# # Final layer normalisation of the second layer: statistics and affine step redistributed over the vector, scalar and pool engines

A Trainium2 kernel in raw Bass, reviewed for correctness before it was run.

## The reference

~~~python
import numpy as np
import jax
import jax.numpy as jnp
def _softmax(x, axis=-1):
    return jax.nn.softmax(x, axis=axis)
def _gelu(x):
    return jax.nn.gelu(x, approximate=True)
def _silu(x):
    return jax.nn.silu(x)
def _sigmoid(x):
    return jax.nn.sigmoid(x)
def _layernorm(x, axis=-1, eps=1e-05):
    m = jnp.mean(x, axis=axis, keepdims=True)
    v = jnp.var(x, axis=axis, keepdims=True)
    return (x - m) / jnp.sqrt(v + eps)
def _scatter_add(tgt, idx, src, axis=0):
    return tgt.at[idx].add(src)
def _segment_sum(src, seg, n):
    return jax.ops.segment_sum(src, seg, n)
kernel_name = 'mk_gnn_preln_d2_gnn_r8_1e8d78'
def setup_inputs(seed: int=0):
    np.random.seed(seed)
    _w = jnp.asarray
    def _rec_inputs():
        import jax
        import jax.numpy as jnp
        _gk = jax.random.key(seed)
        x = -0.0001126 + 1 * jax.random.normal(jax.random.fold_in(_gk, 1), (3750, 256), jnp.float32)
        src = jax.random.randint(jax.random.fold_in(_gk, 2), (120000,), 0, 3750, jnp.int32)
        dst = jnp.minimum((3750 * jax.random.uniform(jax.random.fold_in(_gk, 3), (120000,)) ** 2.0).astype(jnp.int32), 29999)
        _o = jnp.argsort(dst, stable=True)
        src = src[_o]
        dst = dst[_o]
        edge_type_8 = jax.random.randint(jax.random.fold_in(_gk, 12), (120000,), 0, 8, jnp.int32)
        return (x, src, dst, edge_type_8)
    x, src, dst, edge_type_8 = _rec_inputs()
    def _L0_gnn_setup():
        import jax, jax.numpy as jnp
        import numpy as np
        N_NODES = 3750
        N_EDGES = 60000
        IN_FEAT = 256
        OUT_FEAT = 256
        N_RELS = 8
        N_HEADS = 4
        HEAD_DIM = OUT_FEAT // N_HEADS
        LEAKY_SLOPE = 0.2
        key = jax.random.key(seed)
        ks = jax.random.split(key, 8)
        inputs = jax.random.normal(ks[0], (N_NODES, IN_FEAT), dtype=jnp.float32)
        conv_weights = jax.random.normal(ks[1], (N_RELS, N_HEADS, IN_FEAT, HEAD_DIM), dtype=jnp.float32) * (1.0 / np.sqrt(IN_FEAT))
        attn_l = jax.random.normal(ks[2], (N_RELS, N_HEADS, HEAD_DIM), dtype=jnp.float32) * 0.1
        attn_r = jax.random.normal(ks[3], (N_RELS, N_HEADS, HEAD_DIM), dtype=jnp.float32) * 0.1
        h_bias = jax.random.normal(ks[4], (OUT_FEAT,), dtype=jnp.float32) * 0.02
        edge_src = jax.random.randint(ks[5], (N_EDGES,), 0, N_NODES, dtype=jnp.int32)
        edge_dst = jax.random.randint(ks[6], (N_EDGES,), 0, N_NODES, dtype=jnp.int32)
        edge_type = jax.random.randint(ks[7], (N_EDGES,), 0, N_RELS, dtype=jnp.int32)
        return {'inputs': inputs, 'conv_weights': conv_weights, 'attn_l': attn_l, 'attn_r': attn_r, 'h_bias': h_bias, 'edge_src': edge_src, 'edge_dst': edge_dst, 'edge_type': edge_type}
    _L0_gnn_all = _L0_gnn_setup()
    _L0_gnn_in = {k: v for k, v in _L0_gnn_all.items() if k in ('conv_weights', 'attn_l', 'attn_r', 'h_bias')}
    del _L0_gnn_all
    def _L1_gnn_setup():
        import jax, jax.numpy as jnp
        import numpy as np
        N_NODES = 2500
        N_EDGES = 80000
        D = 256
        N_RELS = 8
        N_BASES = 4
        LN_EPS = 1e-05
        key = jax.random.key(seed)
        ks = jax.random.split(key, 8)
        node_feats = jax.random.normal(ks[0], (N_NODES, D), dtype=jnp.float32)
        src = jax.random.randint(ks[1], (N_EDGES,), 0, N_NODES, dtype=jnp.int32)
        dst = jax.random.randint(ks[2], (N_EDGES,), 0, N_NODES, dtype=jnp.int32)
        edge_types = jax.random.randint(ks[3], (N_EDGES,), 0, N_RELS, dtype=jnp.int32)
        basis = jax.random.normal(ks[4], (N_BASES, D, D), dtype=jnp.float32) * (1.0 / np.sqrt(D))
        comp = jax.random.normal(ks[5], (N_RELS, N_BASES), dtype=jnp.float32) * (1.0 / np.sqrt(N_BASES))
        loop_w = jax.random.normal(ks[6], (D, D), dtype=jnp.float32) * (1.0 / np.sqrt(D))
        h_bias = jnp.zeros((D,), dtype=jnp.float32)
        ln_gamma = jnp.ones((D,), dtype=jnp.float32)
        ln_beta = jnp.zeros((D,), dtype=jnp.float32)
        return {'node_feats': node_feats, 'src': src, 'dst': dst, 'edge_types': edge_types, 'basis': basis, 'comp': comp, 'loop_w': loop_w, 'h_bias': h_bias, 'ln_gamma': ln_gamma, 'ln_beta': ln_beta}
    _L1_gnn_all = _L1_gnn_setup()
    _L1_gnn_in = {k: v for k, v in _L1_gnn_all.items() if k in ('basis', 'comp', 'loop_w', 'h_bias', 'ln_gamma', 'ln_beta')}
    del _L1_gnn_all
    return {'x': x, 'src': src, 'dst': dst, 'edge_type_8': edge_type_8, 'L0_gnn_conv_weights': _L0_gnn_in['conv_weights'], 'L0_gnn_attn_l': _L0_gnn_in['attn_l'], 'L0_gnn_attn_r': _L0_gnn_in['attn_r'], 'L0_gnn_h_bias': _L0_gnn_in['h_bias'], 'L1_gnn_basis': _L1_gnn_in['basis'], 'L1_gnn_comp': _L1_gnn_in['comp'], 'L1_gnn_loop_w': _L1_gnn_in['loop_w'], 'L1_gnn_h_bias': _L1_gnn_in['h_bias'], 'L1_gnn_ln_gamma': _L1_gnn_in['ln_gamma'], 'L1_gnn_ln_beta': _L1_gnn_in['ln_beta']}
def reference(x, src, dst, edge_type_8, L0_gnn_conv_weights, L0_gnn_attn_l, L0_gnn_attn_r, L0_gnn_h_bias, L1_gnn_basis, L1_gnn_comp, L1_gnn_loop_w, L1_gnn_h_bias, L1_gnn_ln_gamma, L1_gnn_ln_beta):
    import jax
    import jax.numpy as jnp
    def _L0_gnn_ref(inputs, conv_weights, attn_l, attn_r, h_bias, edge_src, edge_dst, edge_type):
        import jax, jax.numpy as jnp
        import numpy as np
        N_NODES = 3750
        N_EDGES = 60000
        IN_FEAT = 256
        OUT_FEAT = 256
        N_RELS = 8
        N_HEADS = 4
        HEAD_DIM = OUT_FEAT // N_HEADS
        LEAKY_SLOPE = 0.2
        feat_all = jnp.einsum('ni,rhid->rnhd', inputs, conv_weights)
        feat_src_e = feat_all[edge_type, edge_src]
        feat_dst_e = feat_all[edge_type, edge_dst]
        el = jnp.sum(feat_src_e * attn_l[edge_type], axis=-1)
        er = jnp.sum(feat_dst_e * attn_r[edge_type], axis=-1)
        e = jax.nn.leaky_relu(el + er, negative_slope=LEAKY_SLOPE)
        m = jax.ops.segment_max(e, edge_dst, num_segments=N_NODES)
        ex = jnp.exp(e - m[edge_dst])
        denom = jax.ops.segment_sum(ex, edge_dst, num_segments=N_NODES)
        alpha = ex / denom[edge_dst]
        h = jax.ops.segment_sum(alpha[..., None] * feat_src_e, edge_dst, num_segments=N_NODES)
        h = h.reshape(N_NODES, OUT_FEAT) + h_bias
        return h
    def _L1_gnn_ref(node_feats, src, dst, edge_types, basis, comp, loop_w, h_bias, ln_gamma, ln_beta):
        import jax, jax.numpy as jnp
        import numpy as np
        N_NODES = 2500
        N_EDGES = 80000
        D = 256
        N_RELS = 8
        N_BASES = 4
        LN_EPS = 1e-05
        W = jnp.einsum('rb,bio->rio', comp, basis)
        h_all = jnp.einsum('ni,rio->nro', node_feats, W)
        msgs = h_all[src, edge_types]
        agg = jax.ops.segment_sum(msgs, dst, num_segments=node_feats.shape[0])
        rgcn_out = agg + node_feats @ loop_w + h_bias
        h = jax.nn.gelu(rgcn_out + node_feats, approximate=False)
        mu = jnp.mean(h, axis=-1, keepdims=True)
        var = jnp.mean(jnp.square(h - mu), axis=-1, keepdims=True)
        return (h - mu) * jax.lax.rsqrt(var + LN_EPS) * ln_gamma + ln_beta
    h = jnp.maximum(_layernorm(x, axis=-1), 0.0)
    x = x + _L0_gnn_ref(h, L0_gnn_conv_weights, L0_gnn_attn_l, L0_gnn_attn_r, L0_gnn_h_bias, src, dst, edge_type_8)
    h = jnp.maximum(_layernorm(x, axis=-1), 0.0)
    x = x + _L1_gnn_ref(h, src, dst, edge_type_8, L1_gnn_basis, L1_gnn_comp, L1_gnn_loop_w, L1_gnn_h_bias, L1_gnn_ln_gamma, L1_gnn_ln_beta)
    return x
_drawn_inputs = setup_inputs
def setup_inputs(seed=0):
    import zlib
    import numpy as np
    out = dict(_drawn_inputs(seed))
    spreads = {'L1_gnn_h_bias': (0.0, 0.455), 'L1_gnn_ln_gamma': (1.0, 0.2), 'L1_gnn_ln_beta': (0.0, 0.1)}
    factors = {'L0_gnn_h_bias': 2.68}
    for name, (base, spread) in spreads.items():
        noise = np.random.default_rng([zlib.crc32(name.encode()), seed]).standard_normal(out[name].shape)
        drawn = base * np.exp(spread * noise) if base else spread * noise
        out[name] = jnp.asarray(drawn.astype(out[name].dtype))
    for name, factor in factors.items():
        out[name] = (out[name] * factor).astype(out[name].dtype)
    return out
~~~

## The kernel before

This version passed the check below.

Parts that the change does not touch are left out, as marked.

~~~python
from contextlib import ExitStack
import concourse.bass as bass
import numpy as np
from concourse import mybir
N, E, D, NREL, NH, HD = 3750, 120000, 256, 8, 4, 64
NB = 30
TAIL = N - (NB - 1) * 128
PAIRS = (E + NB * 255) // 256
CH = 2 * PAIRS
G = 32
GROUPS = [(k, min(G, CH - k)) for k in range(0, CH, G)]
KT = -(-CH // 128)
ER, EC = 125, 960
EP = E + 128
ROW0 = D + NH
FAR = 1048576.0
NEG = -1e30
CUT = 1e31
BIG = float(2.0**100)
F32, I32, BF16, FR = mybir.dt.float32, mybir.dt.int32, mybir.dt.bfloat16, mybir.dt.float32r
UPPER = -4096
ALU = mybir.AluOpType
ACT = mybir.ActivationFunctionType
AX = mybir.AxisListType.X
VE, SE = mybir.EngineType.DVE, mybir.EngineType.Activation
def program(nc, x, src, dst, et, w0, al, ar, hb0, basis, comp, loopw, hb1, gam, bet, out):
    tab0 = nc.dram_tensor("tab0", [NB * 128 * NREL, ROW0], F32).ap()
    tab1 = nc.dram_tensor("tab1", [NB * 128 * NREL, D], F32).ap()
    w1d = nc.dram_tensor("w1d", [128, 18 * 256], F32).ap()
    sdst = nc.dram_tensor("sdst", [EP, 1], F32).ap()
    skey = nc.dram_tensor("skey", [EP, 1], F32).ap()
    okey = nc.dram_tensor("okey", [E], F32).ap()
    place = nc.dram_tensor("place", [N, 1], F32).ap()
    dlt = nc.dram_tensor("dlt", [KT * 128, 128], BF16).ap()
    typ = nc.dram_tensor("typ", [KT * 128, 128], BF16).ap()
    qd = nc.dram_tensor("qd", [KT * 128, 127], F32).ap()
    maskd = nc.dram_tensor("maskd", [6, KT, 4, 4, G], F32).ap()
    rtot = nc.dram_tensor("rtot", [ER], F32).ap()
    ctx = ExitStack()
    with ctx:
        def sb(name, shape, dt=F32):
            return ctx.enter_context(nc.sbuf_tensor(name, shape, dt))
        def sem(name):
            return ctx.enter_context(nc.semaphore(name))
        def over(name, shape, dt, at):
            return nc.alloc_sbuf_tensor_at(name, shape, dt, offset=at)[tuple(slice(None) for _ in shape)]
        X = sb("X", [128, NB, D])
        acc_at = nc.sbuf_base
        ACC = sb("ACC", [128, NB * ROW0])
        z_at = nc.sbuf_base
        Z = sb("Z", [128, 2 * G * ROW0])
        FE = Z[:, :].rearrange("p (s k f) -> p s k f", s=2, f=ROW0)
        ST = Z[:, 0:2 * NREL * ROW0].rearrange("p (s r f) -> p s r f", s=2, f=ROW0)
        z0 = 2 * NREL * ROW0
        W0 = Z[:, z0:z0 + 4096].rearrange("p (c n) -> p c n", c=2)
        BAS = Z[:, z0 + 4096:z0 + 6144].rearrange("p (c b o) -> p c b o", c=2, b=4)
        PRD = Z[:, z0 + 6144:z0 + 8192]
        OHZ = sb("OHZ", [128, 2 * G * 128])
        OH = OHZ[:, :].rearrange("p (s k d) -> p s k d", s=2, d=128)
        W1 = OHZ[:, 0:4608].rearrange("p (c n) -> p c n", c=2)
        ERB = ACC[:, 6656:6656 + NB * 32]
        DLB = OHZ[:, G * 128:].bitcast(BF16).rearrange("p (s k e) -> p s k e", s=2, e=128)
        ALR = (OHZ[:, 4800:6848], Z[:, z0 + 4096:z0 + 6144])
        DN, SN, TN, KN, JN = (OHZ[0:ER, EC * i:EC * (i + 1)] for i in range(5))
        TK = OHZ[:, 4800:5824].rearrange("p (t e) -> p t e", e=128)
        TL = OHZ[:, 5824:6848].rearrange("p (t e) -> p t e", e=128)
        H = OHZ[:, 6848:7360].rearrange("p (s f) -> p s f", s=2)
        MR = OHZ[0:48, 7360:7872].rearrange("p (g h k) -> p g h k", g=4, h=4)
        ER3 = sb("ER3", [128, 3, NB * 32], BF16)
        idb = sb("idb", [128, 128], BF16)
        DL = sb("DL", [128, KT * 128], BF16)
        KI = sb("KI", [128, KT * 128], I32)
        TD = sb("TD", [128, KT, 128])
        TY = TD[:, :, :].rearrange("p t e -> p (t e)").bitcast(BF16).rearrange("p (s c) -> p s c", s=2)
        iob = sb("iob", [128, 128])
        IDX = sb("IDX", [128, 130])
# ... lines 77 to 83 left out
        WH = (over("wh0", [128, 2, 2048], FR, acc_at), over("wh1", [128, 2, 2304], FR, z_at + 4 * z0))
        WX = (over("wx0", [128, 2, 2048], FR, z_at + 4 * z0 + 32768), over("wx1", [128, 2, 2304], FR, z_at + 4 * z0 + 18432))
        HX = (over("hx0", [128, 2, 2, 256], FR, acc_at + 16384), over("hx1", [128, 2, 2, 256], FR, z_at + 4 * z0 + 36864))
        HM = [t[:, a:a + 512].rearrange("p (s f) -> p s f", s=2) for t, a in ((ACC, 5120), (OHZ, 5632))]
        MT = (ACC[:, 5632:7680], OHZ[:, 4608:5632])
        st6 = sb("st6", [128, NB, 6])
        mv = sb("mv", [128, NB, 2])
        ve = sb("ve", [128, NB])
        sd = sb("sd", [128, NB])
        rs = sb("rs", [128, NB])
        nmr = sb("nmr", [128, NB])
        dn4 = sb("dn4", [128, 2, 4])
        rc4 = sb("rc4", [128, 2, 4])
        H0 = sb("H0", [128, 2, D])
        io30 = sb("io30", [128, NB])
        kid = sb("kid", [128, KT])
        cnp = sb("cnp", [128, 32])
        stt = sb("stt", [128, NB + 1])
        nbf = sb("nbf", [128, NB])
        nbi = sb("nbi", [128, NB], I32)
        nch = sb("nch", [128, NB])
        inc = sb("inc", [128, NB])
        zer = sb("zer", [128, NB])
        bse = sb("bse", [128, NB])
        t830 = sb("t830", [128, KT, NB])
        bk = sb("bk", [128, KT])
        lo = sb("lo", [128, KT])
# ... lines 111 to 116 left out
        ERM = sb("ERM", [128, 1024])
        TLB = ERM[:, 0:512].bitcast(BF16).rearrange("p (t e) -> p t e", e=128)
        TYB = ERM[:, 512:1024].bitcast(BF16).rearrange("p (t e) -> p t e", e=128)
        ERG = sb("ERG", [128, G // 2, 96], BF16)
        TI = OHZ[:, 1920:2944].bitcast(I32).rearrange("p (t e) -> p t e", e=128)
# ... lines 122 to 125 left out
        EV = sb("EV", [128, G * 4])
        E2 = sb("E2", [128, G * 4])
        QQ = sb("QQ", [128, 129])
        FW = sb("FW", [128, 128])
        BW = sb("BW", [128, 128])
        MX = sb("MX", [128, 128])
        ZR = sb("ZR", [128, 128])
        EX = sb("EX", [128, 128])
        PK = sb("PK", [128, 2])
        RV = sb("RV", [1, 2, 128])
        MK = sb("MK", [1, 6, 128])
        MA = sb("MA", [128, 6, KT])
        MB = sb("MB", [128, 4, KT])
        MC = sb("MC", [128, 2, KT])
        sf = sb("sf", [1, 128])
        tb = sb("tb", [1, 128])
        CF = sb("CF", [1, 2, 128])
        CC = sb("CC", [128, 2])
# ... lines 144 to 155 left out
        PB = [ctx.enter_context(nc.psum_tensor(f"PB{i}", [128, 512], F32)) for i in range(8)]
# ... lines 157 to 159 left out
        def sort_if_needed(e):
# ... lines 161 to 179 left out
            def piece(i, second):
# ... lines 181 to 201 left out
                e.indirect_dma_start(place, bass.IndirectOffsetOnAxis(ap=qn[:, 0:1], axis=0), new, None,
                                     bounds_check=N - 1, oob_is_err=False).then_inc(q_s[second], 16)
                if second:
                    link(e.tensor_tensor(pos, cnt, rank, ALU.add))
# ... lines 206 to 246 left out
        s_wm, s_wh, s_wx, s_fm, s_fr = (sem(f"s_{n}") for n in ("wm", "wh", "wx", "fm", "fr"))
        s_h, s_tr, s_hm, s_hi, s_lo = (sem(f"s_{n}") for n in ("h", "tr", "hm", "hi", "lo"))
        s_mm, s_e0, s_ev, s_tl = (sem(f"s_{n}") for n in ("mm", "e0", "ev", "tl"))
        s_key, s_pad, s_minus, s_cn, s_cs, s_flag = (sem(f"s_{n}") for n in ("key", "pad", "minus", "cn", "cs", "flag"))
        s_off, s_bkc, s_bt, s_blk, s_loc, s_pt, s_kt = (sem(f"s_{n}") for n in ("off", "bkc", "bt", "blk", "loc", "pt", "kt"))
        s_m, s_w1p, s_er, s_dp, s_nx, s_mt, s_mr = (sem(f"s_{n}") for n in ("m", "w1p", "er", "dp", "nx", "mt", "mr"))
        s_tu, s_sc, s_ty, s_es, s_oh, s_pick, s_eg = (sem(f"s_{n}") for n in ("tu", "sc", "ty", "es", "oh", "pick", "eg"))
        s_e2, s_et, s_pk, s_row, s_rv, s_cf, s_cc = (sem(f"s_{n}") for n in ("e2", "et", "pk", "row", "rv", "cf", "cc"))
        s_z, s_fx, s_mx, s_zr, s_xr, s_wt, s_fm1, s_ff, s_ef = (
            sem(f"s_{n}") for n in ("z", "fx", "mx", "zr", "xr", "wt", "fm1", "ff", "ef"))
        s_sr, s_pair, s_add, s_acc, s_o1, s_ge, s_id, s_ap, s_pl = (
            sem(f"s_{n}") for n in ("sr", "pair", "add", "acc", "o1", "ge", "id", "ap", "pl"))
        o_dve, o_act, o_pool = (sem(f"o_{n}") for n in ("dve", "act", "pool"))
        d_x = [sem(f"d_x{i}") for i in range(4)]
        d_e = [sem(f"d_e{i}") for i in range(4)]
        d_w = [sem(f"d_w{i}") for i in range(2)]
        d_a = [sem(f"d_a{i}") for i in range(2)]
        d_m = [sem(f"d_m{i}") for i in range(5)]
        d_b = [sem(f"d_b{i}") for i in range(2)]
        d_key = [sem(f"d_key{i}") for i in range(5)]
        d_lw = [sem(f"d_lw{i}") for i in range(2)]
        d_w1 = [sem(f"d_w1{i}") for i in range(2)]
        d_off = sem("d_off")
        d_dlt, d_qd, d_mk = (sem(f"d_{n}") for n in ("dlt", "qd", "mk"))
        d_tab = [sem(f"d_tab{i}") for i in range(2)]
# ... lines 272 to 278 left out
        NG = len(GROUPS)
        full = (NB - 1) * 128
        XS = ((0, 6), (6, 14), (14, NB - 1))
        NORMS = [(0, 6)] + [(a, a + 3) for a in range(6, NB, 3)]
        NPAIR = CH // 2
        FIN = 10
# ... lines 285 to 289 left out
            return GROUPS[g][0] // 2 + q
        def quarters(g):
            return -(-GROUPS[g][1] // 8)
        def batch_no(g, c):
            return 4 * g + c // 8
        def scored(g, half):
            return 2 * g + half + 1
        def landed(layer, g, k):
            if layer == 0:
                return d_fe[g % 2][0], sum(16 * GROUPS[i][1] for i in range(g % 2, g + 1, 2))
            before = sum(16 * GROUPS[i][1] for i in range(g % 2, NG, 2)) if k == 0 else 0
            return d_fe[g % 2][k], before + sum(16 * max(0, min(8, GROUPS[i][1] - 8 * k)) for i in range(g % 2, g + 1, 2))
        class Order:
            def __init__(self, own):
                self.own, self.count, self.past = own, {}, []
            def of(self, s=None):
                s = s or self.own
                self.count[s.num] = n = self.count.get(s.num, 0) + 1
                self.past = [(s, n), *self.past[:1]]
                return s, 1
            def last(self, k=1):
                return self.past[k - 1]
        def head_rows(n):
            return (lambda t: t.rearrange("p (h k) -> p h k", h=4),
                    lambda t: t.rearrange("p (h k) -> p h k", h=4)[:, :, 0],
# ... lines 315 to 322 left out
        def _(sp):
# ... lines 324 to 412 left out
                for g in range(NG):
                    if g + 1 < NG:
                        sp.wait_ge(s_z, g + 1)
                        load_masks(g + 1)
                        sp.wait_ge(s_mx, g + 1)
                        load_steps(g + 1)
                    if g + 2 < NG:
                        sp.wait_ge(s_sc, 2 * g + 2)
                        load_targets(g + 2)
                        sp.wait_ge(s_ty, 2 * g + 2)
                        load_types(g + 2)
            for b in range(4, NB - 1, 5):
                sp.wait_ge(s_ap, (b + 2) // 2)
                sp.wait_ge(s_pl, (b + 1) // 2)
                if b < NB - 1:
                    sp.dma_start(out[(b - 4) * 128:(b + 1) * 128, :].rearrange("(b p) f -> p b f", p=128),
                                 X[:, b - 4:b + 1, :]).then_inc(d_out, 16)
            sp.wait_ge(s_ap, NB // 2)
            sp.wait_ge(s_pl, NB // 2)
            sp.dma_start(out[25 * 128:full, :].rearrange("(b p) f -> p b f", p=128), X[:, 25:NB - 1, :]).then_inc(d_out, 16)
            sp.dma_start(out[full:N, :], X[0:TAIL, NB - 1, :]).then_inc(d_out, 16)
            sp.wait_ge(d_out, 7 * 16)
        @block.gpsimd
        def _(pool):
            o = Order(o_pool)
            pool.memset(IDX[:, :], 0.0).then_inc(*o.of())
            pool.memset(MX[:, :], 0.0).then_inc(*o.of())
            pool.memset(ZR[:, :], 0.0).then_inc(*o.of())
            pool.memset(ones[:, :], 1.0).then_inc(*o.of())
            pool.memset(zer[:, :], 0.0).then_inc(*o.of())
            pool.memset(QQ[:, :], 0.0).then_inc(*o.of())
            pool.memset(sp4[:, :], 0.0).then_inc(*o.of())
            pool.memset(cnp[:, :], 0.0).then_inc(*o.of())
            pool.iota(iob[:, :], [[1, 128]], base=0, channel_multiplier=0,
                      allow_small_or_imprecise_dtypes=True).then_inc(*o.of())
            pool.iota(io30[:, :], [[1, NB]], base=0, channel_multiplier=0,
                      allow_small_or_imprecise_dtypes=True).then_inc(*o.of())
            pool.iota(key16[:, :], [[32, 4], [1, 4]], base=0, channel_multiplier=0,
                      allow_small_or_imprecise_dtypes=True).then_inc(*o.of())
            pool.iota(kid[:, :], [[128, KT]], base=0, channel_multiplier=1,
                      allow_small_or_imprecise_dtypes=True).then_inc(*o.of())
            pool.wait_ge(*o.last())
            pool.affine_select(out=ident[:, :], in_=ident[:, :], compare_op=ALU.not_equal, fill=1.0,
# ... lines 456 to 506 left out
            pool.wait_ge(s_kt, KT)
            for i in range(2):
                pool.wait_ge(d_tab[i], 16 * NB // 2)
                pool.wait_ge(d_w1[i], 16)
            for g in range(NG):
                fetch(0, g, tab0, ROW0)
            pool.wait_ge(s_mm, 10 * NB)
            pool.wait_ge(s_ev, 6 * NB)
            for i in range(2):
                pool.wait_ge(d_tab[i], 16 * NB)
            for g in range(NG):
                fetch(1, g, tab1, D)
            for b in range(1, NB, 2):
                a, r = ACC[:, ROW0 * b:ROW0 * b + D], X[:, b, :]
                pool.wait_ge(s_id, b // 2 + 1)
                pool.tensor_tensor(a, a, rows[:, 2, :], ALU.mult).then_inc(*o.of())
                pool.wait_ge(*o.last())
                pool.tensor_tensor(r, r, a, ALU.add).then_inc(*o.of(s_pl))
        @block.vector
        def _(dv):
            o = Order(o_dve)
            dv.memset(X[:, NB - 1, :], 0.0).then_inc(*o.of(s_zero))
            dv.memset(nxi[:, :], 1 << 20).then_inc(*o.of(s_zero))
            dv.wait_ge(s_const, 1)
            dv.tensor_copy(idb[:, :], ident[:, :]).then_inc(*o.of())
            dv.tensor_copy(pid[:, 0:1], kid[:, 0:1]).then_inc(*o.of())
            dv.wait_ge(*o.last())
            dv.tensor_scalar(pid[:, 1:2], pid[:, 0:1], 28, 2, ALU.bitwise_and, ALU.logical_shift_right).then_inc(*o.of())
            dv.wait_ge(*o.last())
            dv.tensor_scalar(pid[:, 0:1], pid[:, 0:1], 99, None, ALU.bitwise_and).then_inc(*o.of())
# ... lines 537 to 539 left out
            dv.tensor_scalar(pick[:, :], key16[:, :], own[:, 0:1], None, ALU.is_equal).then_inc(*o.of(s_pick))
            def norm_scale(a, b, no):
                dv.wait_ge(*o.last())
                dv.tensor_scalar(ve[:, a:b], mv[:, a:b, 1], 1e-5, None, ALU.add).then_inc(*o.of(s_ve))
                dv.wait_ge(s_sd, no)
                dv.reciprocal(rs[:, a:b], sd[:, a:b]).then_inc(*o.of())
                dv.wait_ge(*o.last())
                dv.scalar_tensor_tensor(nmr[:, a:b], mv[:, a:b, 0], -1.0, rs[:, a:b], ALU.mult,
                                        ALU.mult).then_inc(*o.of(s_nm))
            def first_norm(i):
                a, b = NORMS[i]
                for k in range(a, b):
# ... lines 552 to 554 left out
                    dv.wait_ge(*o.last())
                    dv.bn_aggr(mv[:, k, :], st6[:, k, :]).then_inc(*o.of())
                norm_scale(a, b, i + 1)
            def split(raw, rest, tmp):
                dv.wait_ge(*o.last())
                dv.tensor_scalar(tmp.bitcast(I32), raw.bitcast(I32), UPPER, None, ALU.bitwise_and).then_inc(*o.of(s_wm))
                dv.wait_ge(*o.last())
                dv.tensor_tensor(rest, raw, tmp, ALU.subtract).then_inc(*o.of(s_wx))
            def flat(t):
                return t.rearrange("p c n -> p (c n)")
            def remainder(layer, b):
# ... lines 566 to 575 left out
                dv.wait_ge(*o.last())
                dv.tensor_tensor(HX[layer][:, 1, s, :], t, HM[layer][:, s, :], ALU.subtract).then_inc(*o.of(s_lo))
            def fold():
                for i in range(8):
# ... lines 580 to 592 left out
            def edge_counts():
# ... lines 594 to 625 left out
                for b in range(1, NB):
                    dv.wait_ge(*o.last())
                    dv.tensor_scalar(TN, JN, 128.0 * b, 0.0, ALU.is_lt, ALU.add,
                                     accum_out=cnp[0:ER, b:b + 1]).then_inc(*o.of())
                    if b % 2 == 0:
                        yield
# ... lines 632 to 634 left out
                dv.scalar_tensor_tensor(TN[:, 0:EC - 1], JN[:, 0:EC - 1], 0.0, JN[:, 1:EC], ALU.add, ALU.is_gt,
                                        accum_out=cnp[0:ER, 30:31]).then_inc(*o.of())
                dv.wait_ge(*o.last())
                dv.tensor_tensor(cnp[0:ER, 31:32], JN[:, EC - 1:EC], nxt[:, :], ALU.is_gt).then_inc(*o.of(s_cn))
# ... lines 639 to 646 left out
                dv.scalar_tensor_tensor(nbf[:, :], stt[:, 1:NB + 1], 255.0, stt[:, 0:NB], ALU.add,
                                        ALU.subtract).then_inc(*o.of())
                dv.wait_ge(*o.last())
                dv.tensor_copy(nbi[:, :], nbf[:, :]).then_inc(*o.of())
# ... lines 651 to 656 left out
                dv.wait_ge(*o.last())
                dv.tensor_tensor(bse[:, :], inc[:, :], nch[:, :], ALU.subtract).then_inc(*o.of())
                dv.wait_ge(*o.last())
                dv.scalar_tensor_tensor(bse[:, :], bse[:, :], -128.0, stt[:, 0:NB], ALU.mult, ALU.add).then_inc(*o.of())
# ... lines 661 to 696 left out
                dv.tensor_tensor(TL[:, :, :], TD[:, :, :], lo[:, :].unsqueeze(2).to_broadcast([128, KT, 128]),
                                 ALU.subtract).then_inc(*o.of(s_loc))
                dv.wait_ge(*o.last())
                dv.tensor_copy(TLB[:, :, :], TL[:, :, :]).then_inc(*o.of(s_loc))
# ... lines 701 to 712 left out
            def masks():
# ... lines 714 to 739 left out
                dv.wait_ge(*o.last())
                dv.tensor_scalar(MA[:, 0:2, :], MA[:, 0:2, :], 1.0, CUT, ALU.subtract, ALU.mult).then_inc(*o.of())
                dv.wait_ge(*o.last())
                dv.tensor_scalar(gr, gr, 1.0, CUT, ALU.subtract, ALU.mult).then_inc(*o.of())
                dv.wait_ge(*o.last())
                dv.tensor_scalar(mf, co, 1.0, CUT, ALU.subtract, ALU.mult).then_inc(*o.of())
                dv.wait_ge(*o.last())
                dv.tensor_scalar(mb, cn, 1.0, CUT, ALU.subtract, ALU.mult).then_inc(*o.of(s_m))
                dv.wait_ge(s_mt, 1)
                dv.tensor_copy(MR, PB[5][0:48, 384:512].rearrange("p (g k) -> p g k", g=4).unsqueeze(2)
                               .to_broadcast([48, 4, 4, G])).then_inc(*o.of(s_mr))
            def last_columns(layer, b):
# ... lines 752 to 759 left out
                else:
                    a = ACC[:, ROW0 * b:ROW0 * b + D]
                    dv.tensor_tensor(a, PB[4][:, 0:D], H[:, s, :], ALU.add).then_inc(*o.of())
                    dv.wait_ge(*o.last())
                    dv.tensor_tensor(a, a, rows[:, 1, :], ALU.add).then_inc(*o.of(s_tl))
            first_norm(0)
            remainder(0, 0)
# ... lines 767 to 791 left out
            for i in range(3):
                dv.wait_ge(*o.last())
                dv.tensor_copy(ER3[:, i, :], ERB).then_inc(*o.of(s_er if i == 2 else None))
                if i < 2:
                    dv.wait_ge(*o.last())
                    dv.tensor_tensor(ERB, ERB, ER3[:, i, :], ALU.subtract).then_inc(*o.of())
            dv.wait_ge(s_mm, 5 * NB)
            dv.wait_ge(s_hi, NB)
            dv.wait_ge(*o.last())
            dv.memset(ACC[:, :], 0.0).then_inc(*o.of(s_acc))
            places = {}
            def load_places(g):
# ... lines 804 to 823 left out
            def onehot0(g, c):
# ... lines 825 to 828 left out
                dv.tensor_tensor(OH[:, 0, c:c + w, :], DL[:, k0 + c:k0 + c + w].unsqueeze(2).to_broadcast([128, w, 128]),
                                 lanes.unsqueeze(1).to_broadcast([128, w, 128]), ALU.is_equal).then_inc(*o.of(s_oh))
            def scale_rows(g, c):
                s, n = g % 2, GROUPS[g][1]
# ... lines 833 to 838 left out
            def attend(g):
# ... lines 840 to 851 left out
                dv.wait_ge(d_gm, 16 * g + (16 if n == G else 64))
                dv.tensor_tensor(cgv, first(mf), sp4[:, :], ALU.add).then_inc(*o.of())
                dv.wait_ge(*o.last(2))
                dv.tensor_tensor(g0, first(gr), sp4[:, :], ALU.add).then_inc(*o.of())
                dv.wait_ge(*o.last(2))
                dv.memset(final(CF[:, 1, 0:R]), -CUT).then_inc(*o.of())
# ... lines 858 to 871 left out
                L, B = RV[:, 0, 0:R], RV[:, 1, 0:R]
                Fr, Br = CF[:, 0, 0:R], CF[:, 1, 0:R]
                dv.wait_ge(*o.last())
                dv.tensor_tensor(first(L), first(L), g0, ALU.max).then_inc(*o.of())
                dv.wait_ge(*o.last(2))
                dv.tensor_tensor_scan(tb[:, R - 1::-1] if R == 128 else tb[:, 0:R][:, ::-1],
# ... lines 878 to 883 left out
                dv.wait_ge(*o.last(2))
                dv.tensor_copy(first(Fr), cgv).then_inc(*o.of())
                dv.wait_ge(*o.last(2))
                dv.tensor_tensor(hk(Fr)[:, :, 1:n], hk(mf)[:, :, 1:n], hk(sf[:, 0:R])[:, :, 0:n - 1],
                                 ALU.add).then_inc(*o.of(s_cf))
                dv.wait_ge(*o.last(2))
                dv.tensor_tensor(m0, cgv, first(tb[:, 0:R]), ALU.max).then_inc(*o.of())
                dv.wait_ge(*o.last(2))
                dv.tensor_copy(sp4[:, :], final(sf[:, 0:R])).then_inc(*o.of())
                if g == 1:
                    dv.wait_ge(s_fx, g)
                dv.wait_ge(*o.last())
                dv.tensor_tensor(fz, cgv, m0, ALU.subtract).then_inc(*o.of())
                dv.wait_ge(*o.last())
                dv.tensor_tensor(fz, fz, first(co), ALU.mult).then_inc(*o.of(s_z))
                yield
                dv.wait_ge(s_cc, g + 1)
# ... lines 901 to 907 left out
                dv.wait_ge(*o.last())
                dv.tensor_tensor(ZR[0:R, :], et_, MX[0:R, :], ALU.subtract).then_inc(*o.of(s_zr))
                if g:
                    dv.wait_ge(s_fx, g + 1)
                    dv.tensor_scalar(fm, fe, 1.0, None, ALU.subtract).then_inc(*o.of(s_fm1))
                yield
                if g:
                    dv.wait_ge(s_ff, g)
                    dv.tensor_scalar(F4[:, :], PB[4][:, 400:404], 1.0, None, ALU.add).then_inc(*o.of())
                dv.wait_ge(s_wt, g + 1)
                dv.tensor_copy(FE[:, s, 0:n, D:ROW0],
                               PB[5][:, 256:256 + R].rearrange("p (h k) -> p k h", h=4)).then_inc(*o.of(s_ef))
            def rescale(g):
                at = places[GROUPS[g][0] // 2]
                a = ACC[:, bass.ds(at, D)].rearrange("p (h d) -> p h d", h=4)
                den = ACC[:, bass.ds(dv.snap(at + D, min_val=D, max_val=(NB - 1) * ROW0 + D), 4)]
                dv.wait_ge(*o.last())
                dv.tensor_tensor(a, a, F4[:, :].unsqueeze(2).to_broadcast([128, 4, HD]), ALU.mult).then_inc(*o.of())
                dv.wait_ge(*o.last(2))
                dv.tensor_tensor(den, den, F4[:, :], ALU.mult).then_inc(*o.of())
            lanes, shift = PB[0][:, 0:128], PB[0][:, 128:384]
            dv.wait_ge(*o.last())
            dv.tensor_copy(lanes, iob[:, :]).then_inc(*o.of())
            dv.wait_ge(*o.last())
            types(0)
            load_places(0)
            onehot0(0, 0)
            for g in range(NG):
                k0, n = GROUPS[g]
                q0, before = k0 // 2, 16 if g else 0
                steps = attend(g)
                next(steps)
                next(steps)
# ... lines 941 to 970 left out
            def finish(b):
                s = b % 2
                a = ACC[:, ROW0 * b:ROW0 * b + D].rearrange("p (h d) -> p h d", h=4)
                dv.wait_ge(*o.last())
                dv.tensor_scalar(dn4[:, s, :], ACC[:, ROW0 * b + D:ROW0 * (b + 1)], 1e-30, None, ALU.max).then_inc(*o.of())
                dv.wait_ge(*o.last())
                dv.reciprocal(rc4[:, s, :], dn4[:, s, :]).then_inc(*o.of())
# ... lines 978 to 980 left out
                dv.wait_ge(*o.last())
                dv.tensor_tensor(H0[:, s, :], H0[:, s, :], rows[:, 0, :], ALU.add).then_inc(*o.of())
                dv.wait_ge(*o.last())
                dv.tensor_tensor(X[:, b, :], X[:, b, :], H0[:, s, :], ALU.add).then_inc(*o.of())
                dv.wait_ge(*o.last())
                dv.bn_stats(st6[:, b, :], X[:, b, :]).then_inc(*o.of())
                dv.wait_ge(*o.last())
                dv.bn_aggr(mv[:, b, :], st6[:, b, :]).then_inc(*o.of())
                norm_scale(b, b + 1, FIN + b)
            for i in range(5):
# ... lines 991 to 1009 left out
                    finish(b + 3)
            def onehot(g):
                k0, n = GROUPS[g]
                if g >= 2:
                    dv.wait_ge(s_pair, NPAIR + pair_no(g - 1, 0))
                dv.tensor_tensor(OH[:, g % 2, 0:n, :], DL[:, k0:k0 + n].unsqueeze(2).to_broadcast([128, n, 128]),
                                 lanes.unsqueeze(1).to_broadcast([128, n, 128]), ALU.is_equal).then_inc(*o.of(s_o1))
            dv.wait_ge(s_mm, 10 * NB)
            dv.wait_ge(s_hi, 2 * NB)
            dv.wait_ge(*o.last())
            dv.tensor_copy(lanes, iob[:, :]).then_inc(*o.of())
            dv.tensor_copy(shift, rows[:, 3, :]).then_inc(*o.of())
            dv.wait_ge(*o.last())
            onehot(0)
            onehot(1)
            for g in range(NG):
                k0, n = GROUPS[g]
                load_places(g)
                if g < NB:
                    if g == 0:
                        dv.wait_ge(s_h, 2 * NB)
                    dv.tensor_tensor(X[:, g, :], X[:, g, :], shift, ALU.add).then_inc(*o.of())
                for q in range(n // 2):
                    add(k0 // 2 + q, D, NPAIR)
                if g + 2 < NG:
                    onehot(g + 2)
            def stats(first):
                for b in range(first, first + 10):
                    dv.wait_ge(s_ge, b + 1)
                    dv.wait_ge(*o.last(2))
                    dv.bn_stats(st6[:, b, :], ACC[:, ROW0 * b:ROW0 * b + D]).then_inc(*o.of())
                    dv.wait_ge(*o.last())
                    dv.bn_aggr(mv[:, b, :], st6[:, b, :]).then_inc(*o.of())
            stats(0)
            for first in range(0, NB, 10):
                if first + 10 < NB:
                    stats(first + 10)
                norm_scale(first, first + 10, FIN + NB + first // 10)
                for b in range(first, first + 10, 2):
                    a, r = ACC[:, ROW0 * b:ROW0 * b + D], X[:, b, :]
                    dv.wait_ge(*o.last(2))
                    dv.scalar_tensor_tensor(a, a, mv[:, b, 0:1], rows[:, 2, :], ALU.subtract, ALU.mult).then_inc(*o.of())
                    dv.wait_ge(*o.last())
                    dv.scalar_tensor_tensor(r, a, rs[:, b:b + 1], r, ALU.mult, ALU.add).then_inc(*o.of(s_ap))
        @block.scalar
        def _(ac):
            o = Order(o_act)
            wv = w0.rearrange("r h (c p) d -> c p (r h) d", p=128)
            for c in range(2):
                ac.dma_start(W0[:, c, :].rearrange("p (a d) -> p a d", d=HD), wv[c]).then_inc(d_w[c], 16)
            for a, t in enumerate((al, ar)):
                ac.dma_start(ALR[a], t.rearrange("(o r) h d -> o (r h d)", o=1).to_broadcast([128, 2048])).then_inc(d_a[a], 16)
            ac.dma_start(cmp_[:, :], comp.rearrange("(o r) b -> o (r b)", o=1).to_broadcast([128, 32])).then_inc(d_m[4], 16)
            for i, t in enumerate((hb0, hb1, gam, bet)):
                ac.dma_start(rows[:, i, :], t.rearrange("(o n) -> o n", o=1).to_broadcast([128, D])).then_inc(d_m[i], 16)
            def root(a, b, no):
                ac.wait_ge(s_ve, no)
                ac.activation(sd[:, a:b], ve[:, a:b], ACT.Sqrt).then_inc(*o.of(s_sd))
            def relu(layer, b):
                s, i = b % 2, NB * layer + b
                ac.wait_ge(s_nm, norm_of(b) if layer == 0 else FIN + b)
                if b > 1:
                    ac.wait_ge(s_tr, i - 1)
                    if layer == 1:
                        ac.wait_ge(s_tl, i - 1)
                ac.activation(H[:, s, :], X[:, b, :], ACT.Relu, bias=nmr[:, b:b + 1],
                              scale=rs[:, b:b + 1]).then_inc(*o.of(s_h))
            def upper(layer, b):
                s, i = b % 2, NB * layer + b
# ... lines 1079 to 1090 left out
            for layer in range(2):
# ... lines 1092 to 1123 left out
                def turned(g):
                    d = DLB[:, g % 2, 0:GROUPS[g][1], :].rearrange("p k e -> p (k e)")
                    ac.wait_ge(d_dlb[g % 2], 16 * (g // 2 + 1))
                    ac.activation(d, d, ACT.Abs, bias=kid[:, 0:1], scale=-1.0).then_inc(*o.of())
                    ac.wait_ge(*o.last())
                    ac.activation(d, d, ACT.Relu, bias=ones[:, 0:1], scale=-1.0).then_inc(*o.of(s_tu))
                def stage(g):
                    k0, n = GROUPS[g]
# ... lines 1132 to 1144 left out
                for g in range(NG):
                    k0, n = GROUPS[g]
                    R = 4 * n
                    if g + 1 < NG:
                        turned(g + 1)
                        stage(g + 1)
                    ac.wait_ge(s_z, g + 1)
                    ac.activation(fe, fz, ACT.Exp).then_inc(*o.of(s_fx))
                    ac.wait_ge(s_zr, g + 1)
                    ac.activation(EX[0:R, :], ZR[0:R, :], ACT.Exp).then_inc(*o.of(s_xr))
            ac.wait_ge(s_add, 2 * NPAIR)
            for b in range(NB):
                a = ACC[:, ROW0 * b:ROW0 * b + D]
                ac.activation(a, a, ACT.Gelu).then_inc(*o.of(s_ge))
            for first in range(0, NB, 10):
                root(first, first + 10, FIN + NB + first // 10)
                ac.wait_ge(s_nm, FIN + NB + first // 10)
                for b in range(first + 1, first + 10, 2):
                    a = ACC[:, ROW0 * b:ROW0 * b + D]
                    ac.activation(a, a, ACT.Identity, bias=nmr[:, b:b + 1], scale=rs[:, b:b + 1]).then_inc(*o.of(s_id))
        @block.tensor
        def _(pe):
            def flip(layer, b):
                s, i = b % 2, NB * layer + b
                pe.wait_ge(s_h, i + 1)
                if b > 1:
                    pe.wait_ge(s_lo, i - 1)
                pe.transpose(PB[6 + s][:, 0:128], H[:, s, 0:128], ident[:, :])
                pe.transpose(PB[6 + s][:, 128:256], H[:, s, 128:256], ident[:, :]).then_inc(s_tr, 1)
            def product(layer, b, to, parts):
                s = b % 2
                hx = HX[layer]
# ... lines 1177 to 1205 left out
            def weigh(g, q, width, slot):
# ... lines 1207 to 1211 left out
                pe.matmul(p, OH[:, slot, 2 * q + 1, :], FE[:, g % 2, 2 * q + 1, 0:width],
                          start=False, stop=True).then_inc(s_pair, 1)
                pair += 1
            pe.wait_ge(s_const, 1)
            flip(0, 0)
            for b in range(NB):
# ... lines 1218 to 1224 left out
                if b == 16:
                    pe.wait_ge(s_cn, 1)
                    pe.matmul(PB[5][:, 256:288], ones[0:ER, :], cnp[0:ER, 0:32], start=True, stop=True).then_inc(s_cs, 1)
                if b == 17:
                    pe.wait_ge(s_bkc, 1)
# ... lines 1230 to 1279 left out
            pe.matmul(PB[5][:, 257:256 + KT], MX[:, :], dl[:, 0:KT - 1], start=False, stop=False)
            pe.matmul(PB[5][:, 256:256 + KT], ident[0:1, :], no, start=False, stop=True).then_inc(s_dp, 1)
            pe.wait_ge(s_m, 3)
            pe.matmul(PB[5][:, 264:264 + KT], after, co, start=True, stop=False)
            pe.matmul(PB[5][:, 264:263 + KT], ZR[:, :], co[:, 1:KT], start=False, stop=False)
            pe.matmul(PB[5][:, 264:264 + KT], ident[0:1, :], none, start=False, stop=True).then_inc(s_nx, 1)
            pe.wait_ge(s_m, 4)
            pe.transpose(PB[5][0:48, 384:512], MA[:, :, :].rearrange("p i t -> p (i t)"), ident[:, :]).then_inc(s_mt, 1)
# ... lines 1288 to 1291 left out
            for g in range(NG):
                k0, n = GROUPS[g]
                R = 4 * n
# ... lines 1295 to 1302 left out
                pe.matmul(PB[4][0:R, 256:257], CF[:, 0, 0:R], ones[0:1, 0:1], start=True, stop=True)
                pe.matmul(PB[4][0:R, 257:258], CF[:, 1, 0:R], ones[0:1, 0:1], start=True, stop=True).then_inc(s_cc, 1)
                late(g - 1, 8, 11)
                pe.wait_ge(s_xr, g + 1)
                pe.transpose(PB[5][:, 256:256 + R], EX[0:R, :], ident[0:R, 0:R]).then_inc(s_wt, 1)
                if g:
                    pe.wait_ge(s_fm1, g)
                    pe.matmul(PB[4][:, 400:404], OH[0:1, 0, 0, :], fm, start=True, stop=True).then_inc(s_ff, 1)
                late(g - 1, 11, 16)
                if g + 1 < NG:
# ... lines 1313 to 1318 left out
                if g + 1 < NG:
                    select(g + 1)
            pe.wait_ge(s_nm, FIN)
            flip(1, 0)
            for b in range(NB):
# ... lines 1324 to 1337 left out
_INS = ['x', 'src', 'dst', 'edge_type_8', 'L0_gnn_conv_weights', 'L0_gnn_attn_l', 'L0_gnn_attn_r', 'L0_gnn_h_bias',
        'L1_gnn_basis', 'L1_gnn_comp', 'L1_gnn_loop_w', 'L1_gnn_h_bias', 'L1_gnn_ln_gamma', 'L1_gnn_ln_beta']
def kernel(**inputs):
# ... lines 1341 to 1344 left out
    for name in _INS:
        a = np.ascontiguousarray(inputs[name])
        arrays[f"in_{name}"] = a
        args.append(nc.dram_tensor(f"in_{name}", a.shape, mybir.dt.from_np(a.dtype), kind="ExternalInput").ap())
    o = nc.dram_tensor("out_0", (N, D), F32, kind="ExternalOutput").ap()
# ... lines 1350 to 1353 left out
~~~

## The change

The tail of the kernel is rebalanced. For the last ten node blocks the scalar engine gathers sums during `Gelu` and squared deviations with `ACT.Square`, so the vector engine runs `bn_stats` on twenty blocks only. A new split, `alone(b)`, leaves 12 of 30 blocks wholly to the vector engine. The other 18 are normalised on scalar, multiplied by gamma on vector and added to the residual on pool. Gamma is copied into PSUM beside the other broadcast constants, and the output stores wait on per-kind counts from `so_far`.

~~~diff
--- before.py
+++ after.py
@@ -94,8 +94,9 @@
         nmr = sb("nmr", [128, NB])
         dn4 = sb("dn4", [128, 2, 4])
         rc4 = sb("rc4", [128, 2, 4])
         H0 = sb("H0", [128, 2, D])
+        sm = sb("sm", [128, 2, NB])
         io30 = sb("io30", [128, NB])
         kid = sb("kid", [128, KT])
         cnp = sb("cnp", [128, 32])
         stt = sb("stt", [128, NB + 1])
@@ -255,8 +256,9 @@
         s_z, s_fx, s_mx, s_zr, s_xr, s_wt, s_fm1, s_ff, s_ef = (
             sem(f"s_{n}") for n in ("z", "fx", "mx", "zr", "xr", "wt", "fm1", "ff", "ef"))
         s_sr, s_pair, s_add, s_acc, s_o1, s_ge, s_id, s_ap, s_pl = (
             sem(f"s_{n}") for n in ("sr", "pair", "add", "acc", "o1", "ge", "id", "ap", "pl"))
+        s_nmean, s_sq, s_gm, s_first = (sem(f"s_{n}") for n in ("nmean", "sq", "gm", "first"))
         o_dve, o_act, o_pool = (sem(f"o_{n}") for n in ("dve", "act", "pool"))
         d_x = [sem(f"d_x{i}") for i in range(4)]
         d_e = [sem(f"d_e{i}") for i in range(4)]
         d_w = [sem(f"d_w{i}") for i in range(2)]
@@ -298,8 +300,12 @@
             if layer == 0:
                 return d_fe[g % 2][0], sum(16 * GROUPS[i][1] for i in range(g % 2, g + 1, 2))
             before = sum(16 * GROUPS[i][1] for i in range(g % 2, NG, 2)) if k == 0 else 0
             return d_fe[g % 2][k], before + sum(16 * max(0, min(8, GROUPS[i][1] - 8 * k)) for i in range(g % 2, g + 1, 2))
+        def alone(b):
+            return b % 5 in (0, 2)
+        def so_far(b, kind):
+            return sum(alone(k) == kind for k in range(b + 1))
         class Order:
             def __init__(self, own):
                 self.own, self.count, self.past = own, {}, []
             def of(self, s=None):
@@ -421,15 +427,14 @@
                         load_targets(g + 2)
                         sp.wait_ge(s_ty, 2 * g + 2)
                         load_types(g + 2)
             for b in range(4, NB - 1, 5):
-                sp.wait_ge(s_ap, (b + 2) // 2)
-                sp.wait_ge(s_pl, (b + 1) // 2)
-                if b < NB - 1:
-                    sp.dma_start(out[(b - 4) * 128:(b + 1) * 128, :].rearrange("(b p) f -> p b f", p=128),
-                                 X[:, b - 4:b + 1, :]).then_inc(d_out, 16)
-            sp.wait_ge(s_ap, NB // 2)
-            sp.wait_ge(s_pl, NB // 2)
+                sp.wait_ge(s_ap, so_far(b, True))
+                sp.wait_ge(s_pl, so_far(b, False))
+                sp.dma_start(out[(b - 4) * 128:(b + 1) * 128, :].rearrange("(b p) f -> p b f", p=128),
+                             X[:, b - 4:b + 1, :]).then_inc(d_out, 16)
+            sp.wait_ge(s_ap, so_far(NB - 1, True))
+            sp.wait_ge(s_pl, so_far(NB - 1, False))
             sp.dma_start(out[25 * 128:full, :].rearrange("(b p) f -> p b f", p=128), X[:, 25:NB - 1, :]).then_inc(d_out, 16)
             sp.dma_start(out[full:N, :], X[0:TAIL, NB - 1, :]).then_inc(d_out, 16)
             sp.wait_ge(d_out, 7 * 16)
         @block.gpsimd
@@ -515,14 +520,12 @@
             for i in range(2):
                 pool.wait_ge(d_tab[i], 16 * NB)
             for g in range(NG):
                 fetch(1, g, tab1, D)
-            for b in range(1, NB, 2):
-                a, r = ACC[:, ROW0 * b:ROW0 * b + D], X[:, b, :]
-                pool.wait_ge(s_id, b // 2 + 1)
-                pool.tensor_tensor(a, a, rows[:, 2, :], ALU.mult).then_inc(*o.of())
-                pool.wait_ge(*o.last())
-                pool.tensor_tensor(r, r, a, ALU.add).then_inc(*o.of(s_pl))
+            for b in range(NB):
+                if not alone(b):
+                    pool.wait_ge(s_first, so_far(b, False))
+                    pool.tensor_tensor(X[:, b, :], X[:, b, :], ACC[:, ROW0 * b:ROW0 * b + D], ALU.add).then_inc(*o.of(s_pl))
         @block.vector
         def _(dv):
             o = Order(o_dve)
             dv.memset(X[:, NB - 1, :], 0.0).then_inc(*o.of(s_zero))
@@ -924,9 +927,9 @@
                 dv.wait_ge(*o.last())
                 dv.tensor_tensor(a, a, F4[:, :].unsqueeze(2).to_broadcast([128, 4, HD]), ALU.mult).then_inc(*o.of())
                 dv.wait_ge(*o.last(2))
                 dv.tensor_tensor(den, den, F4[:, :], ALU.mult).then_inc(*o.of())
-            lanes, shift = PB[0][:, 0:128], PB[0][:, 128:384]
+            lanes, shift, gamma = PB[0][:, 0:128], PB[0][:, 128:384], PB[5][:, 0:256]
             dv.wait_ge(*o.last())
             dv.tensor_copy(lanes, iob[:, :]).then_inc(*o.of())
             dv.wait_ge(*o.last())
             types(0)
@@ -1018,8 +1021,9 @@
             dv.wait_ge(s_hi, 2 * NB)
             dv.wait_ge(*o.last())
             dv.tensor_copy(lanes, iob[:, :]).then_inc(*o.of())
             dv.tensor_copy(shift, rows[:, 3, :]).then_inc(*o.of())
+            dv.tensor_copy(gamma, rows[:, 2, :]).then_inc(*o.of())
             dv.wait_ge(*o.last())
             onehot(0)
             onehot(1)
             for g in range(NG):
@@ -1040,18 +1044,32 @@
                     dv.bn_stats(st6[:, b, :], ACC[:, ROW0 * b:ROW0 * b + D]).then_inc(*o.of())
                     dv.wait_ge(*o.last())
                     dv.bn_aggr(mv[:, b, :], st6[:, b, :]).then_inc(*o.of())
             stats(0)
+            stats(10)
+            dv.wait_ge(s_ge, NB)
+            dv.wait_ge(*o.last())
+            dv.tensor_scalar(mv[:, 20:NB, 0], sm[:, 0, 20:NB], 1.0 / D, None, ALU.mult).then_inc(*o.of())
+            dv.tensor_scalar(sm[:, 1, 20:NB], sm[:, 0, 20:NB], -1.0 / D, None, ALU.mult).then_inc(*o.of(s_nmean))
+            norm_scale(0, 10, FIN + NB)
             for first in range(0, NB, 10):
-                if first + 10 < NB:
-                    stats(first + 10)
-                norm_scale(first, first + 10, FIN + NB + first // 10)
-                for b in range(first, first + 10, 2):
+                if first == 0:
+                    norm_scale(10, 20, FIN + NB + 1)
+                for b in range(first, first + 10):
                     a, r = ACC[:, ROW0 * b:ROW0 * b + D], X[:, b, :]
-                    dv.wait_ge(*o.last(2))
-                    dv.scalar_tensor_tensor(a, a, mv[:, b, 0:1], rows[:, 2, :], ALU.subtract, ALU.mult).then_inc(*o.of())
+                    if alone(b):
+                        dv.wait_ge(*o.last(2))
+                        dv.scalar_tensor_tensor(a, a, mv[:, b, 0:1], gamma, ALU.subtract, ALU.mult).then_inc(*o.of())
+                        dv.wait_ge(*o.last())
+                        dv.scalar_tensor_tensor(r, a, rs[:, b:b + 1], r, ALU.mult, ALU.add).then_inc(*o.of(s_ap))
+                    else:
+                        dv.wait_ge(s_id, so_far(b, False))
+                        dv.tensor_tensor(a, a, gamma, ALU.mult).then_inc(*o.of(s_first))
+                if first == 10:
+                    dv.wait_ge(s_sq, 10)
                     dv.wait_ge(*o.last())
-                    dv.scalar_tensor_tensor(r, a, rs[:, b:b + 1], r, ALU.mult, ALU.add).then_inc(*o.of(s_ap))
+                    dv.tensor_scalar(mv[:, 20:NB, 1], mv[:, 20:NB, 1], 1.0 / D, None, ALU.mult).then_inc(*o.of())
+                    norm_scale(20, NB, FIN + NB + 2)
         @block.scalar
         def _(ac):
             o = Order(o_act)
             wv = w0.rearrange("r h (c p) d -> c p (r h) d", p=128)
@@ -1154,15 +1172,28 @@
                     ac.activation(EX[0:R, :], ZR[0:R, :], ACT.Exp).then_inc(*o.of(s_xr))
             ac.wait_ge(s_add, 2 * NPAIR)
             for b in range(NB):
                 a = ACC[:, ROW0 * b:ROW0 * b + D]
-                ac.activation(a, a, ACT.Gelu).then_inc(*o.of(s_ge))
-            for first in range(0, NB, 10):
-                root(first, first + 10, FIN + NB + first // 10)
+                if b < 20:
+                    ac.activation(a, a, ACT.Gelu).then_inc(*o.of(s_ge))
+                else:
+                    ac.activation(a, a, ACT.Gelu, accum_out=sm[:, 0, b:b + 1]).then_inc(*o.of(s_ge))
+            def scaled(first):
                 ac.wait_ge(s_nm, FIN + NB + first // 10)
-                for b in range(first + 1, first + 10, 2):
+                for b in range(first, first + 10):
                     a = ACC[:, ROW0 * b:ROW0 * b + D]
-                    ac.activation(a, a, ACT.Identity, bias=nmr[:, b:b + 1], scale=rs[:, b:b + 1]).then_inc(*o.of(s_id))
+                    if not alone(b):
+                        ac.activation(a, a, ACT.Identity, bias=nmr[:, b:b + 1], scale=rs[:, b:b + 1]).then_inc(*o.of(s_id))
+            root(0, 10, FIN + NB)
+            root(10, 20, FIN + NB + 1)
+            scaled(0)
+            ac.wait_ge(s_nmean, 1)
+            for b in range(20, NB):
+                ac.activation(H0[:, b % 2, :], ACC[:, ROW0 * b:ROW0 * b + D], ACT.Square, bias=sm[:, 1, b:b + 1],
+                              accum_out=mv[:, b, 1:2]).then_inc(*o.of(s_sq))
+            scaled(10)
+            root(20, NB, FIN + NB + 2)
+            scaled(20)
         @block.tensor
         def _(pe):
             def flip(layer, b):
                 s, i = b % 2, NB * layer + b
~~~

## The check

The check is the build for the chip, then a run in the instruction-level simulator with its race detector on. The run must end, and the outputs must be finite and agree with the reference within bounds. The ways it can end:

A. it passes
B. a data race: two accesses to the same memory (SBUF, PSUM or DRAM) that nothing orders, a PSUM bank conflict among them
C. a semaphore race: a wait that different increments can meet, or an increment or clear that is not ordered with a wait and can change what the wait sees
D. deadlock or hang: instructions wait on each other for ever, whether the build finds the cycle, the simulator stops, or the run times out
E. NaN or inf turns up in an output or on the way
F. wrong values: finite, but they differ from the reference by more than the check allows
G. a read of memory that was never written or still holds another tile's data, or an access out of bounds
H. the build refuses the kernel: no space, an operand or instruction that the hardware rules do not allow, or a check of the builder such as low-precision accumulation
I. the chip stops the program with an error

## The review, before the run

**Counts.**
- `alone` is true for b%5 in (0, 2), giving 12 blocks; 18 are not alone.
- `s_id` rises in ascending non-alone order through `scaled(0)`, `scaled(10)`, `scaled(20)`. The vector wait `so_far(b, False)` matches it.
- `s_first` has 18 increments and pool waits 1 to 18. `s_pl` ends at 18 and `s_ap` at 12, which are the final sync waits.
- Stores at b = 4, 9, 14, 19, 24 plus two more make 7, matching `7 * 16`.
- The norm numbers continue 9 + 30 with 40, 41, 42, so `s_ve`, `s_sd` and `s_nm` line up. `s_sq` reaches 10.

**Deadlock.** Scalar runs the Gelus, root 40, root 41, `scaled(0)`, the Squares, `scaled(10)`, root 42, `scaled(20)`. Vector gives `s_nmean` before norm 40 and norm 41 before its first block. It needs the ids of blocks 10 to 19 and `s_sq` before norm 42. Every wait points to earlier work, so there is no cycle.

**ACC and X.**
- The Square reads of blocks 20 to 29 follow Gelu through `s_ge` NB and then `s_nmean`.
- In-place overwrites of those blocks come after `s_sq`: vector directly, scalar through `s_nm` 42.
- Pool's add follows vector's gamma product through `s_first`. The beta addition to X is much earlier in vector order, with waits between.

**sm and mv.**
- Only columns 20 to 29 of `sm` are read. Row 0 comes from Gelu's `accum_out` and is covered by `dv.wait_ge(s_ge, NB)`; row 1 is covered by `s_nmean`.
- While scalar writes `mv[:, b, 1:2]` for b ≥ 20, vector uses only entries below 20.
- The rescale by 1/D waits for `s_sq` 10.

**Gamma in PSUM.**
- The copy into `PB[5][:, 0:256]` follows `s_mm` and `s_hi`, and the next `dv.wait_ge(*o.last())` covers all three copies.
- Each vector operation then has one PSUM input, which the Trainium skill's PSUM page allows.
- The bank choice in `weigh` is not shown. Should its layer-1 ring include bank 5, gamma would be overwritten. The visible layer-1 uses are banks 0, 4, 6 and 7, so this is a smaller doubt.

**Numerics.** The variance is a centred two-pass sum divided by 256. Both block paths give (a − mean)·rs·gamma + X + beta. These are sound.

**Space.** `sm` adds 240 bytes per partition, and four semaphores are added, of which `s_gm` is unused. The build probably still fits.

**H0 as scratch output.** This deserves the least trust:

`ac.activation(H0[:, b % 2, :], ..., ACT.Square, ..., accum_out=mv[:, b, 1:2]).then_inc(*o.of(s_sq))`

Ten of these run after a single `ac.wait_ge(s_nmean, 1)`. Blocks 20, 22, 24, 26 and 28 all write `H0[:, 0, :]`; 21, 23 and so on all write `H0[:, 1, :]`. Scalar waits on nothing between them. No other engine reads the slot, and with no wait there no order arrives transitively either.

Two slots separate only neighbours. At distance two, something like `ac.wait_ge(*o.last(2))` is needed, the idiom the vector program uses.

The rest of the kernel treats issue order as insufficient. The edge-count loop writes its unread scratch `TN` repeatedly and puts `dv.wait_ge(*o.last())` before each write, although only the `accum_out` columns are used. The Trainium skill's ScalarE page says back-to-back ACTIVATEs overlap, so issue order alone is not completion.

The values would be harmless, since nobody reads H0. A detector that wants a semaphore path between two writes of the same bytes would still report blocks 20 and 22. If it exempts write-after-write on one in-order engine, the version passes. PE accumulation without waits shows some exemption exists for that engine.

Earlier use of H0 by `finish` on vector is ordered by `s_nmean`.

Chances: A 0.41, B 0.47, C 0.02, D 0.02, E 0.01, F 0.03, G 0.01, H 0.03, I 0.00.

Forecast: B

## The result

The version failed with a data race.

~~~text
RaceCondition: Single-core race (core 0)
WRITE(H0) without proper synchronization with prior op WRITE(H0) which is Activation instruction #1032, but this WRITE is only synchronized with Activation instructions through #1024.
Prior Instruction I-25790 : ACT Activation wait:S[s_nmean]>=1 out=[dt.float32@H0_set:[[512, 128], [1, 256]], dt.float32@mv_set+41:[[60, 128], [1, 1]]] in=[dt.float32@ACC_set+5200:[[7800, 128], [1, 256]], dt.float32@sm_set+50:[[60, 128], [1, 1]], 1, 0] func=ActivationFunctionType.Square  update:S[s_sq]++1
Current Instruction I-25792 : ACT Activation out=[dt.float32@H0_set:[[512, 128], [1, 256]], dt.float32@mv_set+45:[[60, 128], [1, 1]]] in=[dt.float32@ACC_set+5720:[[7800, 128], [1, 256]], dt.float32@sm_set+52:[[60, 128], [1, 1]], 1, 0] func=ActivationFunctionType.Square  update:S[s_sq]++1
~~~

## The repair

A later version passed the same check. Against the failing version:

~~~diff
--- before.py
+++ after.py
@@ -1182,18 +1182,20 @@
                 for b in range(first, first + 10):
                     a = ACC[:, ROW0 * b:ROW0 * b + D]
                     if not alone(b):
                         ac.activation(a, a, ACT.Identity, bias=nmr[:, b:b + 1], scale=rs[:, b:b + 1]).then_inc(*o.of(s_id))
             root(0, 10, FIN + NB)
             root(10, 20, FIN + NB + 1)
             scaled(0)
             ac.wait_ge(s_nmean, 1)
             for b in range(20, NB):
+                if b >= 22:
+                    ac.wait_ge(s_sq, b - 21)
                 ac.activation(H0[:, b % 2, :], ACC[:, ROW0 * b:ROW0 * b + D], ACT.Square, bias=sm[:, 1, b:b + 1],
                               accum_out=mv[:, b, 1:2]).then_inc(*o.of(s_sq))
             scaled(10)
             root(20, NB, FIN + NB + 2)
             scaled(20)
         @block.tensor
         def _(pe):
             def flip(layer, b):
                 s, i = b % 2, NB * layer + b
~~~

## Why

**The fault.** The lines at fault are in the scalar program:

`for b in range(20, NB):`
`ac.activation(H0[:, b % 2, :], ..., ACT.Square, bias=sm[:, 1, b:b + 1], accum_out=mv[:, b, 1:2]).then_inc(*o.of(s_sq))`

The Squares exist for their `accum_out`, which goes to a different `mv` column for each block. The elementwise result must still be written somewhere, and `H0` serves as scratch with two slots chosen by `b % 2`. Ten trips share two slots, so each slot is written five times. The loop holds no wait; the last one before it is `ac.wait_ge(s_nmean, 1)`. Nothing makes the second write of a slot wait for the first to finish.

**How the message comes about.**
- The prior instruction writes `mv_set+41`. A row of `mv` is 30 pairs, so 41 = 2·20 + 1, which is block 20, column 1.
- Its bias is `sm_set+50`: 50 = 30 + 20, row 1, block 20. Its input is `ACC_set+5200`, which is 260·20.
- The current instruction has 45, 52 and 5720, which all give block 22.
- Both write `H0_set` with no offset, that is slot 0. Block 21 uses the other slot.
- The prior one carries `wait:S[s_nmean]>=1`. The current one carries no wait at all.

The number 1024 fits the code if the tool numbers one per activation. `scaled(0)` runs six Identity activations, for blocks 1, 3, 4, 6, 8 and 9. Counting back from #1032, those are #1026 to #1031, `root(10, 20, ...)` is #1025 and `root(0, 10, ...)` is #1024.

The scalar engine knows that #1024 has finished. `scaled(0)` waits for `s_nm` 40, which vector raises only after waiting for `s_sd` from that root. The wait for `s_nmean` goes back only to the Gelus. So nothing proves that #1032 has completed when block 22 starts.

The checker therefore does not take issue order on the scalar engine as order between two overlapping writes. That holds even though no printed line later reads the overwritten `H0` data.

**The repair.** It adds two lines: `if b >= 22:` and `ac.wait_ge(s_sq, b - 21)`. Only these Squares raise `s_sq`, once each and in block order. The value b − 21 means blocks 20 to b − 2 are complete. Block 22 waits for 1, which is block 20. Block 23 waits for 2, which is block 21. Block 29 waits for 8, which is block 27.

Every reuse of a slot is then behind the completion of its previous writer, while neighbouring Squares may still overlap. This is a real ordering of the two writes, not a way to hide them from the detector. It also covers the odd slot, which the run stopped too early to report.

**What is not involved.** The repair changes nothing else, and the repaired version passed. So gamma in `PB[5]`, the `alone` split, the `so_far` counts, the accumulated statistics and the added semaphores are not faults under this check. The unused `s_gm` also stayed.

**What is not settled.** The evidence does not show whether the failing version's values would have agreed with the reference, since the run ended at the race. Waiting with `ac.wait_ge(*o.last(2))` in the loop, or giving each block its own scratch, should also work. Neither was run.

## On a chip

Harm is unlikely: no printed line reads `H0` after these Squares, and the sums go to separate `mv` columns, so whichever scratch write lands last changes no output. This rests on the code alone; the Trainium skill's ScalarE page does say that back-to-back ACTIVATEs overlap, but neighbouring Squares write different slots, and nothing shown measures two writes at distance two.

## The review in hindsight

The review forecast B and named the exact place and pair: "A detector that wants a semaphore path between two writes of the same bytes would still report blocks 20 and 22." The deciding step was to ask of the scratch output what it asked of real data. It counted the trips against the slots ("Two slots separate only neighbours") and noted that "Scalar waits on nothing between them."

It supported this with the kernel's own habit: the edge-count loop rewrites the scratch `TN`, which no printed line reads, and still waits on `o.last()` each time. The fix it proposed, a wait at distance two, is the ordering that the repair gives through `s_sq`.

Its remaining doubt was whether the detector exempts writes on one in-order engine. The run settled that for the scalar engine: it does not.

## What to carry to other kernels

When an instruction is used only for its `accum_out`, its elementwise output is still a write, and the scratch it goes to needs the same ordering as any other buffer. With n rotating slots, the write at trip b needs a wait or an explicit drain that proves trip b − n is complete, even when both are on the scalar engine, as here, and nobody reads the scratch. A single wait in front of the loop covers only the first use of each slot. Check this whenever a change turns an existing buffer into a throwaway output inside a loop.
